# A change to a kernel

A Trainium2 kernel in Tile for eight cores. Each change is traced through the code before it is run; then its result is given, and at the end why.

## The inputs

From the reference program:

~~~python
kernel_name = 'mk_decoder_postln_d1_seqx_r4_0be323'
~~~

The reference program's inputs, by name, type and shape, before any split over the cores:

~~~text
x: bfloat16 [16, 256, 256]
ctx_1024: bfloat16 [16, 256, 256]
L0_attn_A: bfloat16 [256]
L0_attn_B: bfloat16 [256, 256]
L0_attn_W: bfloat16 [256, 256]
L0_attn_b: bfloat16 [256]
L0_xattn_Wq: bfloat16 [256, 256]
L0_xattn_bq: bfloat16 [256]
L0_xattn_Wk: bfloat16 [256, 256]
L0_xattn_bk: bfloat16 [256]
L0_xattn_Wv: bfloat16 [256, 256]
L0_xattn_bv: bfloat16 [256]
L0_xattn_Wo: bfloat16 [256, 256]
L0_xattn_bo: bfloat16 [256]
L0_ffn_router_w1: bfloat16 [256, 128]
L0_ffn_router_w2: bfloat16 [128, 16]
L0_ffn_w1: bfloat16 [16, 256, 512]
L0_ffn_w2: bfloat16 [16, 256, 512]
L0_ffn_w3: bfloat16 [16, 512, 256]
~~~

## The kernel

This version passes the check below.

~~~python
import numpy as np
import ml_dtypes
from contextlib import ExitStack
from types import SimpleNamespace
import concourse.bass as bass
from concourse import mybir
F32 = mybir.dt.float32
BF16 = mybir.dt.bfloat16
I32 = mybir.dt.int32
ACT = mybir.ActivationFunctionType
ALU = mybir.AluOpType
PSUM = bass.MemoryType.PSUM
WIN = 50
QW = 178
NPM = 5
def input_shard_spec():
    ax = ("core_a", "core_b", "hbm")
    return {"x": (ax, None, None), "ctx_1024": (ax, None, None)}
def _consts():
    pos = np.arange(256, dtype=np.float64)
    inv = 1.0 / 10000.0 ** (np.arange(0, 16, 2) / 16.0)
    fr = pos[None, :] * np.concatenate([inv, inv])[:, None]
    sgn = np.where(np.arange(16) < 8, -1.0, 1.0)[:, None]
    cos, sin = np.cos(fr), np.sin(fr) * sgn
    tabq = np.tile(np.concatenate([cos, sin], 0) / 4.0, (4, 1))
    tabkc = np.tile(cos, (8, 1))
    tabks = np.tile(sin, (8, 1))
    k = np.arange(128)[:, None]
    q = np.arange(256)[None, :]
    m0 = (np.abs(q - k) <= WIN).astype(np.float64)
    m1 = (np.abs(q - k - 128) <= WIN).astype(np.float64)
    ex = np.zeros((128, 2, 128))
    for hf in range(2):
        for j in range(4):
            for i in range(32):
                ex[(hf * 4 + j) * 16 + i % 16, hf, j * 32 + i] = 1
    iota = np.tile(np.arange(256)[None, :], (128, 1))
    parts = [np.eye(128), tabq, tabkc, tabks, m0, m1, ex.reshape(128, 256), iota]
    return np.concatenate(parts, 1).astype(ml_dtypes.bfloat16)
def _body(kx, safe):
    with ExitStack() as st:
        tc, nc, ins, out = kx.tc, kx.tc.nc, kx.ins, kx.out
        cb, cf, ti = kx.cb, kx.cf, kx.ti
        PE, DVE, SC, GP = nc.tensor, nc.vector, nc.scalar, nc.gpsimd
        cp = st.enter_context(tc.tile_pool(name="cp", bufs=1))
        wp = st.enter_context(tc.tile_pool(name="wp", bufs=1))
        rp = st.enter_context(tc.tile_pool(name="rp", bufs=2))
        psB = st.enter_context(tc.tile_pool(name="psB", bufs=2, space=PSUM))
        psC = st.enter_context(tc.tile_pool(name="psC", bufs=1, space=PSUM))
        est = ExitStack()
        ps = SimpleNamespace(E=est.enter_context(tc.tile_pool(name="psE", bufs=4, space=PSUM, reuse_waits="tile")))
        def pA2():
            return ps.A.tile([128, 1024], F32, tag="A", name="psA2")
        def pA(dt=F32):
            if ps.E is None:
                v = pA2()[:, 0:512]
            else:
                v = ps.E.tile([128, 512], F32, tag="E", name="psE1")[:]
            return v if dt == F32 else v.bitcast(BF16)
        def pB(dt=F32):
            t = psB.tile([128, 512], F32, tag="B", name="psB1")
            return t[:] if dt == F32 else t[:].bitcast(BF16)
        cd = psC.tile([128, 1024], F32, name="cd")
        def pD(dt=F32):
            v = cd[:, 512:1024]
            return v if dt == F32 else v.bitcast(BF16)
        cbt = cp.tile([128, 1920], BF16, name="cbt")
        def shared(tag, nm, kb=4):
            return cp.tile([128, kb * 512], BF16, tag=tag, name=nm)
        s5 = shared("S5", "xcn")
        xn = s5[:, 0:1024].rearrange("p (a b) -> p a b", a=4)
        cn = s5[:, 1024:2048].rearrange("p (a b) -> p a b", a=4)
        wn = {}
        s1 = shared("S1", "wn1")
        s3 = shared("S3", "wn2")
        s2 = shared("S2", "wtr")
        s4 = shared("S4", "xcT")
        s6 = shared("S6", "vaug")
        s7 = shared("S7", "kqcat", 9)
        def part(t, i, a=2):
            return t[:, i * 512:(i + 1) * 512].rearrange("p (a b) -> p a b", a=a)
        for i, n in enumerate(("L0_attn_B", "L0_attn_W", "L0_xattn_Wq", "L0_xattn_Wk")):
            wn[n] = part(s1, i)
        for i, n in enumerate(("L0_xattn_Wv", "L0_xattn_Wo")):
            wn[n] = part(s3, i)
        rows = cp.tile([1, 6, 256], BF16, name="rows")
        cft = cp.tile([128, 130], F32, name="cft")
        tit = cp.tile([64, 128], I32, name="tit")
        rw1 = cp.tile([128, 2, 128], BF16, name="rw1")
        rw2 = cp.tile([128, 16], BF16, name="rw2")
        def wload(eng, n):
            eng.dma_start(out=wn[n], in_=ins[n][:, :].rearrange("(j p) f -> p j f", p=128))
        def xload(b):
            nc.sync.dma_start(out=xn[:, 2 * b:2 * b + 2, :], in_=ins["x"][b].rearrange("(h p) d -> p h d", p=128))
        xload(0)
        nc.scalar.dma_start(out=cbt[:, 0:128], in_=cb[:, 0:128])
        wload(nc.sync, "L0_attn_B")
        nc.scalar.dma_start(out=cn, in_=ins["ctx_1024"][:, :, :].rearrange("b (h p) d -> p (b h) d", p=128))
        for i, n in enumerate(("L0_attn_A", "L0_xattn_bk", "L0_attn_b", "L0_xattn_bq", "L0_xattn_bv", "L0_xattn_bo")):
            nc.gpsimd.dma_start(out=rows[0:1, i, :], in_=ins[n][:].rearrange("(o d) -> o d", o=1))
        wload(nc.sync, "L0_attn_W")
        xload(1)
        wload(nc.scalar, "L0_xattn_Wk")
        wload(nc.sync, "L0_xattn_Wq")
        nc.scalar.dma_start(out=cbt[:, 128:], in_=cb[:, 128:])
        wload(nc.sync, "L0_xattn_Wv")
        nc.sync.dma_start(out=cft[:], in_=cf[:, :])
        wload(nc.sync, "L0_xattn_Wo")
        nc.sync.dma_start(out=rw1[:], in_=ins["L0_ffn_router_w1"][:, :].rearrange("(j p) f -> p j f", p=128))
        nc.sync.dma_start(out=rw2[:], in_=ins["L0_ffn_router_w2"][:, :])
        nc.sync.dma_start(out=tit[:], in_=ti[:, :])
        wg = []
        for g in range(4):
            wt = wp.tile([128, 12288], BF16, name=f"wt{g}")
            v = (wt[:, 0:4096].rearrange("p (e j f) -> p e j f", e=4, j=2),
                 wt[:, 4096:8192].rearrange("p (e j f) -> p e j f", e=4, j=2),
                 wt[:, 8192:12288].rearrange("p (e j f) -> p e j f", e=4, j=4))
            wg.append(v)
            for t, n in zip(v, ("L0_ffn_w1", "L0_ffn_w2", "L0_ffn_w3")):
                nc.sync.dma_start(out=t, in_=ins[n][g * 4:(g + 1) * 4].rearrange("e (j p) f -> p e j f", p=128))
        o = 128
        ident = cbt[:, 0:128]
        tabq = cbt[:, o:o + 256]; o += 256
        tabkc = cbt[:, o:o + 256]; o += 256
        tabks = cbt[:, o:o + 256]; o += 256
        mask = cbt[:, o:o + 512]; o += 512
        expand = cbt[:, o:o + 256]; o += 256
        iota = cbt[:, o:o + 256]
        identf = cft[:, 0:128]
        ones = cp.tile([1, 256], BF16, name="ones")
        DVE.memset(ones[:], 1.0)
        onec = cp.tile([128, 1], BF16, name="onec")
        DVE.memset(onec[:], 1.0)
        mhalf = cp.tile([128, 2], F32, name="mhalf")
        DVE.memset(mhalf[:], -0.5)
        vaug = s6[:].rearrange("p (a h i) -> p a h i", a=4, i=32)
        DVE.memset(vaug[:, :, :, 16:17], 1.0)
        rw2f = cp.tile([128, 32], F32, name="rw2f")
        DVE.memset(rw2f[:], 0.0)
        nb = cp.tile([64, 2], F32, name="nb")
        DVE.memset(nb[:], 0.0)
        pms = []
        def warm(n):
            wz = pms[0][:, 0:512]
            for _ in range(n):
                PE.matmul(cd[:, 0:512], wz[:, 0:128], wz, start=True, stop=True)
        for i in range(NPM):
            pm = cp.tile([128, 1336], BF16, name=f"pm{i}")
            pms.append(pm)
            if i == 0:
                DVE.memset(pm[:, 0:512], 0.0)
            DVE.memset(pm[:].rearrange("p (u x) -> p u x", u=2)[:, :, QW:334], 0.0)
        xT = s4[:, 0:1024].rearrange("p (a b) -> p a b", a=2)
        cT = s4[:, 1024:2048].rearrange("p (a b) -> p a b", a=2)
        def tr_act(src, dst, b, cpy, pool=None):
            p = (pool or pA)(BF16)
            for d in range(2):
                for t in range(2):
                    PE.transpose(p[:, d * 256 + t * 128:d * 256 + (t + 1) * 128], src[:, b * 2 + t, d * 128:(d + 1) * 128], ident)
            cpy(dst[:, :, b * 256:(b + 1) * 256], p[:, 0:512].rearrange("p (d t) -> p d t", d=2))
        def tr_w(n):
            p = pA(BF16)
            for k in range(2):
                for j in range(2):
                    PE.transpose(p[:, k * 256 + j * 128:k * 256 + (j + 1) * 128], wn[n][:, j, k * 128:(k + 1) * 128], ident)
            return p[:, 0:512]
        flat = lambda t: t.rearrange("p a b -> p (a b)")
        BT = part(s2, 0)
        WT = part(s2, 1)
        cols = cp.tile([128, 10], F32, name="cols")
        bperm = cp.tile([1, 16, 32], BF16, name="bperm")
        bks = cp.tile([1, 16, 16], BF16, name="bks")
        def acols():
            pcol = pD()
            PE.matmul(pcol[:, 0:1], rows[:, 0, 0:128], ones[0:1, 0:1], start=True, stop=True)
            PE.matmul(pcol[:, 1:2], rows[:, 0, 128:256], ones[0:1, 0:1], start=True, stop=True)
            DVE.tensor_copy(cols[:, 0:2], pcol[:, 0:2])
        hT = cp.tile([128, 2, 512], BF16, name="hT")
        def ssm_u(b):
            cs = slice(b * 256, (b + 1) * 256)
            pu = pB()
            for n in range(2):
                for k in range(2):
                    PE.matmul(pu[:, n * 256:(n + 1) * 256], BT[:, k, n * 128:(n + 1) * 128], xT[:, k, cs], start=(k == 0), stop=(k == 1))
            return pu
        def scan(b, pu, ns=(0, 1)):
            cs = slice(b * 256, (b + 1) * 256)
            for n in ns:
                DVE.tensor_tensor_scan(hT[:, n, cs], cols[:, n:n + 1].broadcast_to([128, 256]),
                                       pu[:, n * 256:(n + 1) * 256], 0.0, ALU.mult, ALU.add)
        def rstd_of(mv, nm):
            ve = rp.tile([128, 2], F32, name="ve" + nm, tag="ve")
            r = rp.tile([128, 2], F32, name="rstd" + nm, tag="rstd")
            GP.tensor_scalar(ve[:], mv[:, :, 1], 1e-5, None, ALU.add)
            GP.tensor_tensor(r[:], ve[:], mhalf[:], ALU.pow)
            return r
        x1t = cp.tile([128, 1024], F32, tag="S8", name="x1")
        x1 = x1t[:].rearrange("p (a b) -> p a b", a=4)
        x1T = cp.tile([128, 2, 512], BF16, name="x1T")
        def ln1_a(b):
            py = pB()
            for h in range(2):
                t = 2 * b + h
                pys = py[:, h * 256:(h + 1) * 256]
                PE.matmul(pys, ones[0:1, 0:128], rows[0:1, 2, :], start=(h == 0), stop=False, skip_group_check=True)
                PE.matmul(pys, ident, xn[:, t, :], start=False, stop=False, skip_group_check=True)
            return py
        def ln1_b(b, py):
            mv = rp.tile([128, 2, 2], F32, name="mv1", tag="mv")
            for n in range(2):
                for h in range(2):
                    t = 2 * b + h
                    PE.matmul(py[:, h * 256:(h + 1) * 256], hT[:, n, t * 128:(t + 1) * 128], WT[:, n, :], start=False, stop=(n == 1), skip_group_check=True)
            for h in range(2):
                bs = rp.tile([128, 6], F32, name="bs", tag="bs", bufs=4)
                DVE.bn_stats(bs[:], py[:, h * 256:(h + 1) * 256])
                DVE.bn_aggr(mv[:, h, :], bs[:])
            return py, mv, rstd_of(mv, "1")
        def ln1_x(b, py, mv, r):
            for h in range(2):
                DVE.tensor_scalar(x1[:, 2 * b + h, :], py[:, h * 256:(h + 1) * 256], mv[:, h, 0:1], r[:, h:h + 1], ALU.subtract, ALU.mult)
        def ln1_c(b):
            pt = pB()
            for h in range(2):
                for d in range(2):
                    PE.transpose(pt[:, d * 256 + h * 128:d * 256 + (h + 1) * 128], x1[:, 2 * b + h, d * 128:(d + 1) * 128], identf)
            SC.copy(x1T[:, :, b * 256:(b + 1) * 256], pt.rearrange("p (d t) -> p d t", d=2))
        wkA = s2[:, 1024:1536].rearrange("p (k h i) -> p k h i", k=2, i=16)
        wkB = s2[:, 1536:2048].rearrange("p (k h i) -> p k h i", k=2, i=16)
        wq = cp.tile([128, 2, 16, 32], BF16, name="wq")
        wvT = part(s3, 2)
        woT = part(s3, 3)
        kr = cp.tile([128, 2, 512], BF16, name="kr")
        kcat = s7[:, 0:2048].rearrange("p (a b) -> p a b", a=4)
        qcat = s7[:, 2048:4096].rearrange("p (a b) -> p a b", a=4)
        def prep_k():
            hv = lambda i: rows[:, i, :].rearrange("o (h i) -> o h i", i=16)
            GP.tensor_copy(bks[:, :, 0:8], hv(1)[:, :, 8:16])
            GP.tensor_copy(bks[:, :, 8:16], hv(1)[:, :, 0:8])
            GP.tensor_copy(bperm[:, :, 0:16], hv(3))
            GP.tensor_copy(bperm[:, :, 16:24], hv(3)[:, :, 8:16])
            GP.tensor_copy(bperm[:, :, 24:32], hv(3)[:, :, 0:8])
            srcs = [bperm[:].rearrange("o h i -> o (h i)")[:, g * 128:(g + 1) * 128] for g in range(4)]
            srcs += [rows[:, 1, 0:128], rows[:, 1, 128:256]]
            srcs += [bks[:].rearrange("o h i -> o (h i)")[:, g * 128:(g + 1) * 128] for g in range(2)]
            return srcs
        def kqcols(srcs):
            pc = pD()
            for i, s in enumerate(srcs):
                PE.matmul(pc[:, i:i + 1], s, ones[0:1, 0:1], start=True, stop=True)
            DVE.tensor_copy(cols[:, 2:10], pc[:, 0:8])
        def prep_wk():
            pv = tr_w("L0_xattn_Wk").rearrange("p (k h i) -> p k h i", k=2, i=16)
            SC.copy(wkA, pv)
            SC.copy(wkB[:, :, :, 0:8], pv[:, :, :, 8:16])
            SC.copy(wkB[:, :, :, 8:16], pv[:, :, :, 0:8])
        def prep_q():
            pv = tr_w("L0_xattn_Wq").rearrange("p (k h i) -> p k h i", k=2, i=16)
            SC.copy(wq[:, :, :, 0:16], pv)
            SC.copy(wq[:, :, :, 16:24], pv[:, :, :, 8:16])
            SC.copy(wq[:, :, :, 24:32], pv[:, :, :, 0:8])
        def kproj(b, m):
            cs = slice(b * 256, (b + 1) * 256)
            p = pB() if b else pA()
            for i, wk in enumerate((wkA, wkB)):
                for k in range(2):
                    PE.matmul(p[:, i * 256:(i + 1) * 256], wk[:, k].rearrange("p h i -> p (h i)")[:, m * 128:(m + 1) * 128], cT[:, k, cs], start=(k == 0), stop=(k == 1))
            return p
        def kstt(b, m, p):
            cs = slice(b * 256, (b + 1) * 256)
            t1 = rp.tile([128, 256], BF16, name="t1", tag="t1")
            t2 = rp.tile([128, 256], BF16, name="t2", tag="t2")
            DVE.scalar_tensor_tensor(t1[:], p[:, 0:256], cols[:, 6 + m:7 + m], tabkc, ALU.add, ALU.mult)
            DVE.scalar_tensor_tensor(t2[:], p[:, 256:512], cols[:, 8 + m:9 + m], tabks, ALU.add, ALU.mult)
            DVE.tensor_tensor(kr[:, m, cs], t1[:], t2[:], ALU.add)
        def kexp(b, gg):
            cs = slice(b * 256, (b + 1) * 256)
            p = pB() if b else pA()
            for i in range(2):
                PE.matmul(p[:, i * 256:(i + 1) * 256], expand[:, i * 128:(i + 1) * 128], kr[:, gg, cs], start=True, stop=True)
            SC.copy(kcat[:, gg * 2:gg * 2 + 2, cs], p.rearrange("p (g t) -> p g t", g=2))
        def vproj(b):
            p = pB() if b else pA()
            for h in range(2):
                t = 2 * b + h
                ps = p[:, h * 256:(h + 1) * 256]
                for k in range(2):
                    PE.matmul(ps, cT[:, k, t * 128:(t + 1) * 128], wvT[:, k, :], start=(k == 0), stop=False)
                PE.matmul(ps, ones[0:1, 0:128], rows[0:1, 4, :], start=False, stop=True)
            SC.copy(vaug[:, 2 * b:2 * b + 2, :, 0:16], p.rearrange("p (t h i) -> p t h i", t=2, i=16))
        def qproj(b, gg):
            cs = slice(b * 256, (b + 1) * 256)
            p = pB()
            for i in range(2):
                g = gg * 2 + i
                for k in range(2):
                    PE.matmul(p[:, i * 256:(i + 1) * 256], wq[:, k, g * 4:(g + 1) * 4, :].rearrange("p h i -> p (h i)"), x1T[:, k, cs], start=(k == 0), stop=(k == 1))
            return p
        def qstt(b, gg, p):
            cs = slice(b * 256, (b + 1) * 256)
            for i in range(2):
                g = gg * 2 + i
                DVE.scalar_tensor_tensor(qcat[:, g, cs], p[:, i * 256:(i + 1) * 256], cols[:, 2 + g:3 + g], tabq, ALU.add, ALU.mult)
        attnT = cp.tile([128, 2, 512], BF16, name="attnT")
        pmi = [0]
        mband = bass.AP(tensor=mask.tensor, offset=mask.offset, ap=[mask.ap[0], [0, 2], [334, 2], [1, QW]])
        recs = cp.tile([128, 4, 16], F32, name="recs")
        mneg = cp.tile([128, 512], BF16, name="mneg")
        GP.tensor_scalar(mneg[:], mask, -1.0, 1e9, ALU.add, ALU.mult)
        mnegb = bass.AP(tensor=mneg[:].tensor, offset=mneg[:].offset, ap=[mneg[:].ap[0], [334, 2], [1, QW]])
        if safe:
            mbias = cp.tile([128, 512], F32, name="mbias")
            DVE.tensor_scalar(mbias[:], mask, -1.0, 1e9, ALU.add, ALU.mult)
        def safe_pm(b, i):
            pm = pms[pmi[0] % NPM]
            pmi[0] += 1
            c = b * 256
            for u in range(2):
                j = (i % 2) * 2 + u
                r = slice(32 * j, 32 * j + 32)
                for qt in range(2):
                    S = pA()
                    PE.matmul(S[:, 0:256], qcat[r, i // 2, c + qt * 128:c + (qt + 1) * 128], kcat[r, i // 2, c:c + 256], start=True, stop=True)
                    sm = rp.tile([128, 256], F32, name="sm", tag="th", bufs=1)
                    mx = rp.tile([128, 1], F32, name="mx", tag="mx")
                    e = rp.tile([128, 256], BF16, name="e", tag="t1")
                    DVE.tensor_tensor(sm[:], S[:, 0:256], mbias[:, qt * 256:(qt + 1) * 256], ALU.add)
                    DVE.tensor_reduce(mx[:], sm[:], mybir.AxisListType.X, ALU.max)
                    DVE.tensor_scalar(mx[:], mx[:], -1.0, None, ALU.mult)
                    SC.activation(e[:], sm[:], ACT.Exp, bias=mx[:, 0:1])
                    pt = pA(BF16)
                    for kt in range(2):
                        PE.transpose(pt[:, kt * 128:(kt + 1) * 128], e[:, kt * 128:(kt + 1) * 128], ident)
                    DVE.tensor_copy(pm[:, u * 668:u * 668 + 512].rearrange("p (k x) -> p k x", k=2)[:, :, qt * 128:(qt + 1) * 128],
                                    pt[:, 0:256].rearrange("p (k x) -> p k x", k=2))
            return pm
        pvb = {}
        def attn(b):
            c = b * 256
            pvs = pvb[b] = [pB(), pB()] if b else [cd[:, 0:512], cd[:, 512:1024]]
            blk = lambda t, w: t.rearrange("p (k w) -> p k w", w=w)[:, :, 0:QW]
            def scores(i):
                sc = pA2()[:]
                if b:
                    for u in range(2):
                        PE.matmul(sc[:, u * 512:(u + 1) * 512].rearrange("p (k w) -> p k w", k=2)[:, :, 0:QW], ident, mnegb,
                                  start=True, stop=False, skip_group_check=True)
                for kt in range(2):
                    for u in range(2):
                        j = (i % 2) * 2 + u
                        r = slice(32 * j, 32 * j + 32)
                        PE.matmul(sc[:, u * 512 + kt * 256:u * 512 + kt * 256 + QW], kcat[r, i // 2, c + kt * 128:c + (kt + 1) * 128],
                                  qcat[r, i // 2, c + 78 * kt:c + 78 * kt + QW], start=(b == 0), stop=True, skip_group_check=True)
                return sc
            def softm(sc):
                pm = pms[pmi[0] % NPM]
                pmi[0] += 1
                v = blk(pm[:], 334)
                SC.activation(v, blk(sc, 256), ACT.Exp)
                if not b:
                    v4 = v.rearrange("p (u k) w -> p u k w", u=2)
                    DVE.tensor_tensor(v4, v4, mband, ALU.mult)
                return pm
            def pv(i, pm):
                for u in range(2):
                    h = i * 2 + u
                    for qt in range(2):
                        for kt in range(2):
                            o_ = u * 668 + kt * 256 + qt * 128
                            PE.matmul(pvs[qt][:, h * 32:h * 32 + 17], pm[:, o_:o_ + 128],
                                      vaug[:, b * 2 + kt, h, 0:17], start=(kt == 0), stop=(kt == 1))
            pl = []
            for i in range(8):
                pl.append(safe_pm(b, i) if safe else softm(scores(i)))
                if i >= 2:
                    pv(i - 2, pl[i - 2])
                if i < 7:
                    yield
            pv(6, pl[6])
            pv(7, pl[7])
            yield
        def norm(b):
            c = b * 256
            pvs = pvb[b]
            p = pD(BF16) if b else cd[:, 0:512].bitcast(BF16)
            for qt in range(2):
                rec = recs[:, b * 2 + qt, :]
                at = rp.tile([128, 256], BF16, name="at", tag="at")
                v = pvs[qt].rearrange("p (h w) -> p h w", w=32)
                DVE.reciprocal(rec, v[:, :, 16])
                DVE.tensor_tensor(at[:].rearrange("p (h w) -> p h w", w=16), v[:, :, 0:16],
                                  rec.rearrange("p (h o) -> p h o", o=1).broadcast_to([128, 16, 16]), ALU.mult)
                for d in range(2):
                    PE.transpose(p[:, d * 256 + qt * 128:d * 256 + (qt + 1) * 128], at[:, d * 128:(d + 1) * 128], ident)
            SC.copy(attnT[:, :, c:c + 256], p[:, 0:512].rearrange("p (d t) -> p d t", d=2))
        x2 = cp.tile([128, 4, 256], F32, name="x2")
        x2b = cp.tile([128, 4, 256], BF16, name="x2b")
        def post_a(b):
            x2p = rp.tile([128, 2, 256], F32, name="x2p", tag="x2p")
            mv = rp.tile([128, 2, 2], F32, name="mv2", tag="mv")
            p = pD()
            for h in range(2):
                PE.matmul(p[:, h * 256:(h + 1) * 256], ones[0:1, 0:128], rows[0:1, 5, :], start=(h == 0), stop=False, skip_group_check=True)
            for h in range(2):
                t = 2 * b + h
                for d in range(2):
                    PE.matmul(p[:, h * 256:(h + 1) * 256], attnT[:, d, t * 128:(t + 1) * 128], woT[:, d, :], start=False, stop=(d == 1), skip_group_check=True)
            bss = []
            for h in range(2):
                t = 2 * b + h
                DVE.tensor_tensor(x2p[:, h, :], p[:, h * 256:(h + 1) * 256], x1[:, t, :], ALU.add)
                bs = rp.tile([128, 6], F32, name="bs", tag="bs", bufs=4)
                bss.append(bs)
                if h:
                    DVE.bn_stats(bss[0][:], x2p[:, 0, :])
            DVE.bn_stats(bss[1][:], x2p[:, 1, :])
            for h in range(2):
                DVE.bn_aggr(mv[:, h, :], bss[h][:])
            return x2p, mv, rstd_of(mv, "2")
        def post_b(b, x2p, mv, r):
            for h in range(2):
                t = 2 * b + h
                DVE.tensor_scalar(x2[:, t, :], x2p[:, h, :], mv[:, h, 0:1], r[:, h:h + 1], ALU.subtract, ALU.mult)
                GP.tensor_copy(x2b[:, t, :], x2[:, t, :])
            pt = pD()
            for h in range(2):
                for d in range(2):
                    PE.transpose(pt[:, d * 256 + h * 128:d * 256 + (h + 1) * 128], x2[:, 2 * b + h, d * 128:(d + 1) * 128], identf)
            hi = rp.tile([128, 512], BF16, name="hi", tag="hi")
            SC.copy(hi[:], pt)
            return pt, hi
        def post_c(b, pt, hi):
            lo = rp.tile([128, 512], BF16, name="lo", tag="lo")
            DVE.tensor_tensor(lo[:], pt, hi[:], ALU.subtract)
            return hi, lo
        def router_a(b, hi, lo):
            ph = pD()
            for i, t in enumerate((hi, lo)):
                for k in range(2):
                    PE.matmul(ph[:, 0:256], rw1[:, k, :], t[:, k * 256:(k + 1) * 256], start=(i == 0 and k == 0), stop=(i == 1 and k == 1))
            th = rp.tile([128, 256], F32, name="th", tag="th", bufs=1)
            SC.activation(th[:], ph[:, 0:256], ACT.Tanh, scale=0.5)
            return ph, th
        def router_b(b, ph, th):
            sh = rp.tile([128, 256], F32, name="sh", tag="sh", bufs=1)
            DVE.scalar_tensor_tensor(sh[:], th[:], 1.0, ph[:, 0:256], ALU.add, ALU.mult)
            pl = pD()
            for hf in range(2):
                PE.matmul(pl[hf * 32:hf * 32 + 32, 0:128], rw2f[:], sh[:, hf * 128:(hf + 1) * 128], start=True, stop=True)
            return pl
        def topk(b, pl):
            lv = rp.tile([64, 192], F32, name="lv", tag="lv")
            lw = rp.tile([64, 128], F32, name="lw", tag="lw")
            tk[b] = lv
            DVE.scalar_tensor_tensor(lv[:, 0:128].bitcast(I32), pl[0:64, 0:128].bitcast(I32), -256, tit[:], ALU.bitwise_and, ALU.bitwise_or)
            cur = lv[:, 0:128]
            for r in range(8):
                v = lv[:, 128 + 8 * r:136 + 8 * r]
                DVE.max(v, cur)
                if r < 7:
                    DVE.match_replace(lw[:], v, cur, -3.0e38)
                    cur = lw[:]
                yield
        tk = {}
        def merge(b):
            lv = tk[b]
            M = rp.tile([16, 64], F32, name="M", tag="M")
            h1 = lv[32:48, 128:192]
            rev = bass.AP(tensor=h1.tensor, offset=h1.offset + 63, ap=[h1.ap[0], [-1, 64]])
            DVE.tensor_tensor(M[:], lv[0:16, 128:192], rev, ALU.max)
            ii = rp.tile([16, 64], I32, name="ii", tag="ii")
            idx = rp.tile([16, 64], BF16, name="idx", tag="idx")
            DVE.tensor_scalar(ii[:], M[:].bitcast(I32), 255, None, ALU.bitwise_and)
            DVE.tensor_copy(idx[:], ii[:])
            return M, idx
        def weights(b, M):
            lv = tk[b]
            sc = -0.5 if b else -1.0
            mx = rp.tile([16, 1], F32, name="mx", tag="mx1")
            DVE.tensor_tensor(mx[:], lv[0:16, 128:129], lv[32:48, 128:129], ALU.max)
            DVE.tensor_scalar(nb[0:16, b:b + 1], mx[:], sc, None, ALU.mult)
            DVE.tensor_scalar(nb[32:48, b:b + 1], mx[:], sc, None, ALU.mult)
            eL = rp.tile([64, 128], F32, name="eL", tag="eL", bufs=1)
            eM = rp.tile([16, 64], F32, name="eM", tag="eM", bufs=1)
            fn = ACT.Tanh if b else ACT.Exp
            SC.activation(eM[:], M[:], fn, bias=nb[0:16, b:b + 1], scale=-sc)
            SC.activation(eL[:], lv[:, 0:128], fn, bias=nb[:, b:b + 1], scale=-sc)
            if b:
                dL = rp.tile([64, 128], F32, name="dL", tag="dL", bufs=1)
                for t, n in ((eM, 16), (eL, 64)):
                    d = dL[0:n, 0:t[:].shape[1]]
                    DVE.tensor_scalar(d, t[:], -1.0, 1.0, ALU.mult, ALU.add)
                    DVE.reciprocal(d, d)
                    DVE.scalar_tensor_tensor(t[:], t[:], 1.0, d, ALU.add, ALU.mult)
            Z = rp.tile([64, 1], F32, name="Z", tag="Z")
            S = rp.tile([16, 2], F32, name="S", tag="S")
            DVE.tensor_reduce(S[:, 0:1], eM[:], mybir.AxisListType.X, ALU.add)
            DVE.tensor_reduce(Z[:], eL[:], mybir.AxisListType.X, ALU.add)
            DVE.tensor_tensor(S[:, 1:2], Z[0:16, :], Z[32:48, :], ALU.add)
            DVE.scalar_tensor_tensor(S[:, 0:1], S[:, 1:2], 1e-9, S[:, 0:1], ALU.mult, ALU.add)
            DVE.reciprocal(S[:, 0:1], S[:, 0:1])
            wv = rp.tile([16, 64], BF16, name="wv", tag="wv")
            DVE.tensor_scalar(wv[:], eM[:], S[:, 0:1], None, ALU.mult)
            return wv
        XTs, PTs = [], []
        Zl = []
        Ps = {}
        def gather_a(b, idx, eg):
            if eg == 0:
                XTs.append(shared("S1" if b == 0 else "S3", f"XT{b}")[:].rearrange("p (d e c) -> p d e c", d=2, e=16))
                Ps[b] = shared("S5", f"P{b}")[:].rearrange("p (d e c) -> p d e c", d=2, e=16)
            P = Ps[b]
            pi = pD()
            for e in range(8):
                ee = eg * 8 + e
                PE.matmul(pi[:, e * 64:(e + 1) * 64], ident[0:16, ee:ee + 1].broadcast_to([16, 128]), idx[:], start=True, stop=True)
            ib = rp.tile([128, 512], BF16, name="ib", tag="ib", bufs=2)
            SC.copy(ib[:], pi)
            for hf in range(2):
                DVE.tensor_scalar(P[:, hf, eg * 8:(eg + 1) * 8, :].rearrange("p e c -> p (e c)"), ib[:], cft[:, 128 + hf:129 + hf], None, ALU.is_equal)
        def gather_b(b, eg, cps):
            P, XT = Ps[b], XTs[b]
            if b == 0:
                pa = pA2()
            for dt in range(2):
                pg = pB() if b else pa[:, dt * 512:(dt + 1) * 512]
                for hf in range(2):
                    PE.matmul(pg, x2b[:, b * 2 + hf, dt * 128:(dt + 1) * 128],
                              P[:, hf, eg * 8:(eg + 1) * 8, :].rearrange("p e c -> p (e c)"), start=(hf == 0), stop=(hf == 1))
                cps[dt](XT[:, dt, eg * 8:(eg + 1) * 8, :].rearrange("p e c -> p (e c)"), pg)
        def pt_cols(b, idx, wv):
            pc = pD()
            for i, t in enumerate((idx, wv)):
                for par in range(2):
                    PE.matmul(pc[par * 64:(par + 1) * 64, i * 8:(i + 1) * 8], t[:], ident[0:16, par:16:2], start=True, stop=True)
            wc = rp.tile([128, 16], F32, name="wc", tag="wc")
            DVE.tensor_copy(wc[:], pc[:, 0:16])
            PTt = cp.tile([128, 1024], F32, tag="S8", name="PT1")[:].bitcast(BF16) if b else shared("S4", "PT0")[:]
            PTs.append(PTt.rearrange("p (e c) -> p e c", e=8))
            return wc
        def pt_build(b, wc, p_, eng):
            eng.tensor_scalar(PTs[b][:, p_, :], iota, wc[:, p_:p_ + 1], wc[:, 8 + p_:9 + p_], ALU.is_equal, ALU.mult)
        def ffn(b, hooks):
            XT = XTs[b]
            acc = cd[:, 0:512]
            Zt = shared("S6", f"Z{b}")[:].rearrange("p (e c) -> p e c", e=8)
            hhs = {}
            def combine(p_):
                for hf in range(2):
                    PE.matmul(acc[:, hf * 256:(hf + 1) * 256], PTs[b][:, p_, hf * 128:(hf + 1) * 128], Zt[:, p_],
                              start=(p_ == 0 and hf == 0), stop=(p_ == 7), skip_group_check=True)
            def gv(p_):
                w1, w2, w3 = wg[p_ // 2]
                pa = pA2()
                pg, pv = pa[:, 0:512], pa[:, 512:1024]
                for w, pp in ((w1, pg), (w2, pv)):
                    for i in range(2):
                        e = 2 * p_ + i
                        for ft in range(4):
                            for dt in range(2):
                                PE.matmul(pp[:, i * 256 + ft * 64:i * 256 + (ft + 1) * 64], w[:, e % 4, dt, ft * 128:(ft + 1) * 128], XT[:, dt, e, :],
                                          start=(dt == 0), stop=(dt == 1))
                sg = rp.tile([128, 512], BF16, name="sg", tag="sg", bufs=3)
                SC.activation(sg[:], pg, ACT.Silu)
                hh = hhs[p_] = rp.tile([128, 8, 64], BF16, name="hh", tag="hh", bufs=3)
                DVE.tensor_tensor(hh[:].rearrange("p a b -> p (a b)"), pv, sg[:], ALU.mult)
            def yz(p_):
                w3, hh = wg[p_ // 2][2], hhs[p_]
                py = pB()
                for ft in range(4):
                    for i in range(2):
                        e = 2 * p_ + i
                        PE.matmul(py[i * 64:(i + 1) * 64, 0:256], hh[:, i * 4 + ft, :], w3[:, e % 4, ft, :], start=(ft == 0), stop=(ft == 3))
                SC.copy(Zt[:, p_], py[:, 0:256])
            for p_ in range(8):
                gv(p_)
                if p_ >= 1:
                    yz(p_ - 1)
                if p_ >= 2:
                    combine(p_ - 2)
                for h in hooks.get(p_, ()):
                    h()
            yz(7)
            combine(6)
            combine(7)
            return acc
        def tail(b, acc):
            chk = b == 0 and not safe
            W = 514 if chk else 512
            fin = cp.tile([128, W], BF16, name=f"fin{b}")
            if chk:
                ok = rp.tile([128, 64], F32, name="ok", tag="ok")
                okc = rp.tile([128, 1], F32, name="okc", tag="okc")
                sf = recs[:].rearrange("p a b -> p (a b)")
                DVE.tensor_scalar(ok[:], sf, 1e25, None, ALU.is_lt)
                DVE.scalar_tensor_tensor(ok[:], sf, 1e-30, ok[:], ALU.is_gt, ALU.mult)
                DVE.tensor_reduce(okc[:], ok[:], mybir.AxisListType.X, ALU.min)
                DVE.tensor_copy(fin[:, 512:514], okc[:, 0:1].broadcast_to([128, 2]))
            x3p = rp.tile([128, 2, 256], F32, name="x3p", tag="x2p")
            mv = rp.tile([128, 2, 2], F32, name="mv3", tag="mv")
            for h in range(2):
                DVE.tensor_tensor(x3p[:, h, :], acc[:, h * 256:(h + 1) * 256], x2[:, 2 * b + h, :], ALU.add)
                bs = rp.tile([128, 6], F32, name="bs", tag="bs", bufs=4)
                DVE.bn_stats(bs[:], x3p[:, h, :])
                DVE.bn_aggr(mv[:, h, :], bs[:])
            r = rstd_of(mv, "3")
            for h in range(2):
                DVE.tensor_scalar(fin[:, h * 256:(h + 1) * 256], x3p[:, h, :], mv[:, h, 0:1], r[:, h:h + 1], ALU.subtract, ALU.mult)
            evt = shared("S7", "every0", 9) if b == 0 else wp.tile([128, 12288], BF16, tag="wt0", name="every1")
            ev = evt[:, 0:8 * W].rearrange("p (r f) -> p r f", r=8)
            with tc.collective(replica_groups=[list(range(8))], shared_outs=[ev], sems=1) as cc:
                (recv,) = cc.sems
                cc.remote_dma_broadcast_einops(ev, fin[:], remote_sem=recv, repeat="R p f -> S p R f")
                cc.wait_inc(recv, 16, acquire=[ev])
            for h, eng in ((0, nc.sync), (1, nc.scalar if b else nc.sync)):
                eng.dma_start(out=out[:, :, :].rearrange("(r b) (h p) d -> b h p r d", r=8, p=128)[b, h],
                              in_=ev[:, :, h * 256:(h + 1) * 256])
            return ev
        def check(ev):
            okr = rp.tile([128, 1], BF16, name="okr", tag="okr")
            DVE.tensor_reduce(okr[:], ev[:, :, 512], mybir.AxisListType.X, ALU.min)
            po = pD()
            PE.matmul(po[0:1, 0:1], okr[:], onec[:], start=True, stop=True)
            DVE.tensor_copy(kx.okn[:], po[0:1, 0:1])
        E = mybir.EngineType
        st.enter_context(tc.manual_schedule(engines={E.PE, E.Activation, E.DVE}))
        step = lambda g: next(g, None)
        warm(5)
        tr_act(xn, xT, 0, DVE.tensor_copy)
        warm(2)
        DVE.tensor_copy(flat(BT), tr_w("L0_attn_B"))
        acols()
        pu = ssm_u(0)
        SC.copy(flat(WT), tr_w("L0_attn_W"))
        tr_act(cn, cT, 0, SC.copy)
        scan(0, pu)
        py = ln1_a(0)
        srcs = prep_k()
        prep_wk()
        l0 = ln1_b(0, py)
        kqcols(srcs)
        kp0 = kproj(0, 0)
        prep_q()
        kp1 = kproj(0, 1)
        kstt(0, 0, kp0)
        ln1_x(0, *l0)
        SC.copy(flat(wvT), tr_w("L0_xattn_Wv"))
        kexp(0, 0)
        ln1_c(0)
        kstt(0, 1, kp1)
        vproj(0)
        tr_act(xn, xT, 1, DVE.tensor_copy)
        q0 = qproj(0, 0)
        q1 = qproj(0, 1)
        kexp(0, 1)
        qstt(0, 0, q0)
        tr_act(cn, cT, 1, DVE.tensor_copy)
        qstt(0, 1, q1)
        pu = ssm_u(1)
        pw = tr_w("L0_xattn_Wo")
        DVE.tensor_copy(flat(woT), pw)
        est.close()
        ps.E = None
        ps.A = st.enter_context(tc.tile_pool(name="psA", bufs=2, space=PSUM, reuse_waits="tile"))
        DVE.tensor_scalar(rw2f[:, 0:16], rw2[:], 0.5, None, ALU.mult)
        g = attn(0)
        step(g)
        step(g)
        scan(1, pu, (0,))
        step(g)
        scan(1, pu, (1,))
        step(g)
        py = ln1_a(1)
        step(g)
        l1 = ln1_b(1, py)
        step(g)
        step(g)
        step(g)
        kp0 = kproj(1, 0)
        norm(0)
        ln1_x(1, *l1)
        ln1_c(1)
        pa0 = post_a(0)
        kstt(1, 0, kp0)
        kp1 = kproj(1, 1)
        pb0 = post_b(0, *pa0)
        kexp(1, 0)
        kstt(1, 1, kp1)
        pc0 = post_c(0, *pb0)
        ra0 = router_a(0, *pc0)
        q0 = qproj(1, 0)
        kexp(1, 1)
        rb0 = router_b(0, *ra0)
        qstt(1, 0, q0)
        q1 = qproj(1, 1)
        tkg = topk(0, rb0)
        step(tkg)
        qstt(1, 1, q1)
        vproj(1)
        g = attn(1)
        for i in range(6):
            step(g)
            step(tkg)
        step(tkg)
        step(tkg)
        M, idx = merge(0)
        gather_a(0, idx, 0)
        step(g)
        gather_a(0, idx, 1)
        step(g)
        gather_b(0, 0, (SC.copy, DVE.tensor_copy))
        norm(1)
        gather_b(0, 1, (SC.copy, DVE.tensor_copy))
        wv = weights(0, M)
        wc0 = pt_cols(0, idx, wv)
        pt_build(0, wc0, 0, DVE)
        pt_build(0, wc0, 1, DVE)
        V = SimpleNamespace()
        def h0():
            V.pa = post_a(1)
            for p_ in range(2, 5):
                pt_build(0, wc0, p_, DVE)
        def h1():
            V.pb = post_b(1, *V.pa)
            for p_ in range(5, 8):
                pt_build(0, wc0, p_, DVE)
        def h2():
            V.ra = router_a(1, *post_c(1, *V.pb))
        def h3():
            V.tk = topk(1, router_b(1, *V.ra))
            step(V.tk)
        def rounds(n):
            def f():
                for _ in range(n):
                    step(V.tk)
            return f
        def h5():
            V.M, V.idx = merge(1)
            gather_a(1, V.idx, 0)
        def h6():
            gather_b(1, 0, (SC.copy, SC.copy))
            gather_a(1, V.idx, 1)
        def h7():
            gather_b(1, 1, (SC.copy, SC.copy))
        acc = ffn(0, {0: [h0], 1: [h1], 2: [h2], 3: [h3, rounds(2)], 4: [rounds(4)], 5: [rounds(1), h5], 6: [h6], 7: [h7]})
        ev0 = tail(0, acc)
        wv = weights(1, V.M)
        wc1 = pt_cols(1, V.idx, wv)
        for p_ in range(8):
            pt_build(1, wc1, p_, GP)
        acc = ffn(1, {})
        tail(1, acc)
        if not safe:
            check(ev0)
def kernel(tc, ins, outs):
    nc = tc.nc
    cb_np = _consts()
    cb = nc.inline_tensor(cb_np, name="cb")
    cf_np = np.zeros((128, 130), np.float32)
    cf_np[:, :128] = np.eye(128)
    cf_np[:, 128] = np.arange(128)
    cf_np[:, 129] = np.arange(128) + 128
    cf = nc.inline_tensor(cf_np, name="cf")
    ti = nc.inline_tensor((np.arange(128, dtype=np.int32)[None, :] + 128 * (np.arange(64, dtype=np.int32)[:, None] >= 32)).astype(np.int32), name="ti")
    kx = SimpleNamespace(tc=tc, ins=ins, out=outs[0], cb=cb, cf=cf, ti=ti)
    with tc.tile_pool(name="gp", bufs=1) as gp:
        kx.okn = gp.tile([1, 1], I32, name="okn")
        _body(kx, False)
        n = nc.values_load(kx.okn[:], min_val=0, max_val=128)
        with tc.If(n < 128, preferred_fallthrough_block=False):
            _body(kx, True)
~~~

## The check

Each version is built for the chip and then run in the instruction-level simulator with its race detector on. The run must end, and the outputs must be finite and agree with the reference within bounds. A version can fail by a data race, a semaphore race, a deadlock, NaN or inf, wrong values, a read of memory that it has not written, or a refusal by the build. The simulator fills memory that was never written with NaN and refuses most reads of bytes that still belong to an earlier tile. Tile gives a tile its slot at its first write; tiles of one tag take their slots in the order in which the code first writes them, while other ready work may be reordered; a deadlock over slots is found when the kernel is built.

## Change 1, to the kernel above

~~~diff
--- before.py
+++ after.py
@@ -140,10 +140,10 @@
         nb = cp.tile([64, 2], F32, name="nb")
         DVE.memset(nb[:], 0.0)
         pms = []
-        def warm(n):
-            wz = pms[0][:, 0:512]
+        def warm(n, dst=None, src=None):
+            wz = cbt[:, 128:640] if src is None else src
             for _ in range(n):
-                PE.matmul(cd[:, 0:512], wz[:, 0:128], wz, start=True, stop=True)
+                PE.matmul(cd[:, 0:512] if dst is None else dst, wz[:, 0:128], wz, start=True, stop=True, skip_group_check=True)
         for i in range(NPM):
             pm = cp.tile([128, 1336], BF16, name=f"pm{i}")
             pms.append(pm)
@@ -158,8 +158,8 @@
                 for t in range(2):
                     PE.transpose(p[:, d * 256 + t * 128:d * 256 + (t + 1) * 128], src[:, b * 2 + t, d * 128:(d + 1) * 128], ident)
             cpy(dst[:, :, b * 256:(b + 1) * 256], p[:, 0:512].rearrange("p (d t) -> p d t", d=2))
-        def tr_w(n):
-            p = pA(BF16)
+        def tr_w(n, pool=None):
+            p = (pool or pA)(BF16)
             for k in range(2):
                 for j in range(2):
                     PE.transpose(p[:, k * 256 + j * 128:k * 256 + (j + 1) * 128], wn[n][:, j, k * 128:(k + 1) * 128], ident)
@@ -321,7 +321,7 @@
                 for qt in range(2):
                     S = pA()
                     PE.matmul(S[:, 0:256], qcat[r, i // 2, c + qt * 128:c + (qt + 1) * 128], kcat[r, i // 2, c:c + 256], start=True, stop=True)
-                    sm = rp.tile([128, 256], F32, name="sm", tag="th", bufs=1)
+                    sm = rp.tile([128, 256], F32, name="sm", tag="smx", bufs=1)
                     mx = rp.tile([128, 1], F32, name="mx", tag="mx")
                     e = rp.tile([128, 256], BF16, name="e", tag="t1")
                     DVE.tensor_tensor(sm[:], S[:, 0:256], mbias[:, qt * 256:(qt + 1) * 256], ALU.add)
@@ -341,6 +341,7 @@
             blk = lambda t, w: t.rearrange("p (k w) -> p k w", w=w)[:, :, 0:QW]
             def scores(i):
                 sc = pA2()[:]
+                warm(1, sc[:, 0:512])
                 if b:
                     for u in range(2):
                         PE.matmul(sc[:, u * 512:(u + 1) * 512].rearrange("p (k w) -> p k w", k=2)[:, :, 0:QW], ident, mnegb,
@@ -625,15 +626,17 @@
         E = mybir.EngineType
         st.enter_context(tc.manual_schedule(engines={E.PE, E.Activation, E.DVE}))
         step = lambda g: next(g, None)
-        warm(5)
+        wz0 = pms[0][:, 0:512]
+        warm(5, None, wz0)
         tr_act(xn, xT, 0, DVE.tensor_copy)
-        warm(2)
+        warm(2, None, wz0)
         DVE.tensor_copy(flat(BT), tr_w("L0_attn_B"))
         acols()
         pu = ssm_u(0)
         SC.copy(flat(WT), tr_w("L0_attn_W"))
         tr_act(cn, cT, 0, SC.copy)
         scan(0, pu)
+        tr_act(xn, xT, 1, DVE.tensor_copy)
         py = ln1_a(0)
         srcs = prep_k()
         prep_wk()
@@ -644,60 +647,62 @@
         kp1 = kproj(0, 1)
         kstt(0, 0, kp0)
         ln1_x(0, *l0)
-        SC.copy(flat(wvT), tr_w("L0_xattn_Wv"))
         kexp(0, 0)
+        pw = tr_w("L0_xattn_Wv")
         ln1_c(0)
+        SC.copy(flat(wvT), pw)
         kstt(0, 1, kp1)
-        vproj(0)
-        tr_act(xn, xT, 1, DVE.tensor_copy)
         q0 = qproj(0, 0)
         q1 = qproj(0, 1)
+        qstt(0, 0, q0)
         kexp(0, 1)
-        qstt(0, 0, q0)
-        tr_act(cn, cT, 1, DVE.tensor_copy)
+        vproj(0)
+        tr_act(cn, cT, 1, SC.copy)
         qstt(0, 1, q1)
         pu = ssm_u(1)
-        pw = tr_w("L0_xattn_Wo")
-        DVE.tensor_copy(flat(woT), pw)
         est.close()
         ps.E = None
         ps.A = st.enter_context(tc.tile_pool(name="psA", bufs=2, space=PSUM, reuse_waits="tile"))
+        g = attn(0)
+        step(g)
+        step(g)
+        scan(1, pu, (0,))
+        step(g)
+        scan(1, pu, (1,))
+        DVE.tensor_copy(flat(woT), tr_w("L0_xattn_Wo", pB))
+        step(g)
         DVE.tensor_scalar(rw2f[:, 0:16], rw2[:], 0.5, None, ALU.mult)
-        g = attn(0)
-        step(g)
-        step(g)
-        scan(1, pu, (0,))
-        step(g)
-        scan(1, pu, (1,))
         step(g)
         py = ln1_a(1)
+        kp0 = kproj(1, 0)
+        kstt(1, 0, kp0)
+        step(g)
+        step(g)
         step(g)
         l1 = ln1_b(1, py)
-        step(g)
-        step(g)
-        step(g)
-        kp0 = kproj(1, 0)
         norm(0)
+        kp1 = kproj(1, 1)
         ln1_x(1, *l1)
+        pa0 = post_a(0)
         ln1_c(1)
-        pa0 = post_a(0)
-        kstt(1, 0, kp0)
-        kp1 = kproj(1, 1)
+        kstt(1, 1, kp1)
+        kexp(1, 0)
+        q0 = qproj(1, 0)
+        warm(4)
+        qstt(1, 0, q0)
         pb0 = post_b(0, *pa0)
-        kexp(1, 0)
-        kstt(1, 1, kp1)
+        q1 = qproj(1, 1)
+        kexp(1, 1)
+        vproj(1)
+        warm(3)
         pc0 = post_c(0, *pb0)
+        qstt(1, 1, q1)
+        g = attn(1)
+        step(g)
         ra0 = router_a(0, *pc0)
-        q0 = qproj(1, 0)
-        kexp(1, 1)
+        step(g)
         rb0 = router_b(0, *ra0)
-        qstt(1, 0, q0)
-        q1 = qproj(1, 1)
         tkg = topk(0, rb0)
-        step(tkg)
-        qstt(1, 1, q1)
-        vproj(1)
-        g = attn(1)
         for i in range(6):
             step(g)
             step(tkg)
@@ -705,12 +710,11 @@
         step(tkg)
         M, idx = merge(0)
         gather_a(0, idx, 0)
-        step(g)
+        warm(2)
         gather_a(0, idx, 1)
-        step(g)
         gather_b(0, 0, (SC.copy, DVE.tensor_copy))
+        gather_b(0, 1, (SC.copy, DVE.tensor_copy))
         norm(1)
-        gather_b(0, 1, (SC.copy, DVE.tensor_copy))
         wv = weights(0, M)
         wc0 = pt_cols(0, idx, wv)
         pt_build(0, wc0, 0, DVE)
~~~

### Trace

1. Hunks in order.
 - `warm` gains `dst`, `src` and `skip_group_check`; its default source becomes `cbt[:, 128:640]`.
 - `tr_w` gains `pool`.
 - `sm` moves from tag "th" to "smx".
 - `scores` gains `warm(1, sc[:, 0:512])` (psA).
 - The first warms take `wz0`; the transpose of x batch 1 moves ahead of `ln1_a(0)`.
 - The Wv transpose, `qstt(0,0)` and `vproj(0)` are reordered, and the cT copy moves from DVE to SC (psE, psB).
 - Wo moves behind `est.close()` into psB.
 - `kproj(1,0)`, `kstt`, `post_a`, `kexp`, `qproj`, `vproj(1)` and the router move around `attn(0)` and `attn(1)`.
 - Warms on `cd[:, 0:512]` are added; `norm(1)` moves behind both `gather_b(0, ...)` calls.

2. `warm` operands. The stationary operand is `cbt[:, 128:256]` and the moving one is 512 bf16 columns, giving 512 fp32, one bank. The bytes come from `cbt[:, 128:] <- cb[:, 128:]`, a DMA issued earlier in the code, and are finite cos/sin tables. The opening calls pass `wz0`, zeroed by the `i == 0` memset of columns 0:512. Every source is written before it is read.

3. Does the warm in `scores` spoil the sums? For b=0, each score matmul has `start=(b == 0)`, so it overwrites its 178 columns. For b=1, the `mnegb` matmul with `start=True` clears bank 0's bits and rewrites columns 0:178 and 256:434; the `start=False` scores then add to that. `softm` reads only those columns through `blk`. The warm's remains at 178:256 and 434:512 are never read.

 The warm spans 128 rows, and for b=0 the next write to the bank is a 32-row tile. The Trainium skill's PSUM page warns of different row tiles of one tiling mode in one bank. A full-array matmul shares row groups with every row tile, and matmuls start and complete in program order, so this pair is not two disjoint row tiles. No collision follows from it.

4. `cd[:, 0:512]` during live data. `attn(0)` keeps its sums in both halves of `cd`. The default-destination warms come after `norm(0)`: `warm(4)` and `warm(3)` are before `attn(1)`, whose sums are in psB. `norm(0)`'s last use of that half is `SC.copy(attnT...)`, and Tile tracks the write-after-read. `warm(2)` sits between gathers that use `pD`, the other bank. `ffn(0)` opens `acc` with `start` at `p_ == 0 and hf == 0`, which clears the bits left by warming; hf=1 then overwrites. Correct values result.

5. Is `pD` used while `attn(0)` owns `cd[:, 512:1024]`? Between its first `pv` and `norm(0)` stand `scan`, `tr_w(..., pB)`, `ln1_a`, `kproj(1,0)` (pB because b=1), `kstt` and `ln1_b`. None calls `pD`. `post_a(0)` follows `norm(0)`.

6. Generator trips. `attn(0)` needs 8 steps: 2+1+1+1+3 = 8 before `norm(0)`. `attn(1)` gets 1+1+6 = 8. `topk` yields 8 times; it had 1+6+2 = 9 steps and now has 6+2 = 8. Trip 1 does the pack and r=0, trip 8 does r=7's `DVE.max`. All 64 maxima exist before `merge(0)`.

7. psE, four slots, in first-write order: x0, B, W, c0, x1, Wk, kp0, Wq, kp1, kexp00, Wv, kexp01, v0, c1. x1 needs x0's DVE copy, already ahead on DVE. kp1 is held until `kstt(0,1)`; kexp00 and Wv can take the slots of Wk (SC copies) and kp0 (`kstt(0,0)`). v0 comes after `kstt(0,1)` in the code, and its `wvT` is copied earlier on SC. No PE write waits on later PE work.

8. psB, two slots: pu0, py0, x1T0, q0, q1, pu1, Wo, py1, kp0, kp1, x1T1, kexp10, q0', q1', kexp11, v1, then the two pvs of `attn(1)`.
 - Wo needs q1's slot, freed by `qstt(0,1)` earlier.
 - py1 needs pu1, whose two scans precede it.
 - kp0 needs Wo's DVE copy; kp1 needs `kstt(1,0)`, placed earlier, while py1 remains open.
 - x1T1 needs `ln1_x(1)`, which precedes it.

 The suspicious one is v1: `qstt(1,1,q1)` now comes after `vproj(1)` and `post_c`. If v1 takes kexp11's slot, it waits only for the SC copy ahead of it. If it takes q1's, DVE must reach `qstt` past `post_c`; that needs `pt` (PE transposes before v1) and `hi` (SC copy before kexp11's). No cycle on either choice. The pvs are first written at i=2, after everything is released, and no `pB` occurs until `norm(1)`, since `gather_b(0, ...)` uses `pA2`.

9. Router inside `attn(1)`. `ph` and `th` live across `step(g)`. In the fast body that step touches psA and `pm` only. In the safe body `sm` under tag "th", `bufs=1`, would be first written while `th` still awaits `router_b`; tag "smx" removes that cycle. The safe step calls no `pD`.

10. Space of the safe body, bytes per partition rounded to 32: cp 83936 (with `mbias` 2048, five `pm` at 2688); rp 28608 including the new 1024; wp 98304; gp 32. The total is 210880 against about 212,800, leaving about 1,900. The fast body lacks `mbias` and "smx" and is smaller.

11. Data order. `kexp(1,0)` follows `kstt(1,0)`; `kexp(1,1)` follows `kstt(1,1)`; `qproj(1,*)` follows `ln1_c(1)`; `attn(1)` follows both `qstt(1,*)` and `vproj(1)`. `woT` is written before `post_a(0)`. `mv`, `rstd` and `x2p` hold at most two live tiles. py1's later `start=False` matmuls are in a bank that kp0 does not touch. Each read still has its producer ahead of it.

12. Weighing: no fault was met. The riskiest new access is the warm into `sc` ahead of accumulating scores, closed by the `mnegb` matmul's `start=True`; next is v1's slot, closed by the kexp11 copy. The slim SBUF margin remains as residual doubt. The forecast is a pass.

Verdict before the run: it passes the check (chance of passing: 85 in 100).

### Result

The version passed the check.

## Why change 1 passed

A near version deadlocked:

~~~text
concourse.bass_interp.DeadlockException: Deadlock detected!
Tile every0_1427 (needed by I-1429, InstRemoteDMABroadcastHostgenTriggerAnt from kernel.py::612) is waiting for a slot of tag 'S7' of pool 'cp' (bufs=1); all of that tag's slots are held by kqcat_124.
If the tiles on a line above must be live at the same time, raise bufs= for their tag or give some of them another tag.
Core 0, ins I-382, BassTilePoolBoundary (release boundary of pool psE) from kernel.py::664 deadlocked waiting for instruction I-419, InstTensorCopy from kernel.py::672 to complete in instruction I-382
[cut]
~~~

From that version to this one:

~~~diff
--- before.py
+++ after.py
@@ -159,6 +159,6 @@
                     PE.transpose(p[:, d * 256 + t * 128:d * 256 + (t + 1) * 128], src[:, b * 2 + t, d * 128:(d + 1) * 128], ident)
             cpy(dst[:, :, b * 256:(b + 1) * 256], p[:, 0:512].rearrange("p (d t) -> p d t", d=2))
-        def tr_w(n):
-            p = pA(BF16)
+        def tr_w(n, pool=None):
+            p = (pool or pA)(BF16)
             for k in range(2):
                 for j in range(2):
@@ -322,5 +322,5 @@
                     S = pA()
                     PE.matmul(S[:, 0:256], qcat[r, i // 2, c + qt * 128:c + (qt + 1) * 128], kcat[r, i // 2, c:c + 256], start=True, stop=True)
-                    sm = rp.tile([128, 256], F32, name="sm", tag="th", bufs=1)
+                    sm = rp.tile([128, 256], F32, name="sm", tag="smx", bufs=1)
                     mx = rp.tile([128, 1], F32, name="mx", tag="mx")
                     e = rp.tile([128, 256], BF16, name="e", tag="t1")
@@ -645,5 +645,4 @@
         kp0 = kproj(0, 0)
         prep_q()
-        pu = ssm_u(1)
         kp1 = kproj(0, 1)
         kstt(0, 0, kp0)
@@ -661,5 +660,5 @@
         tr_act(cn, cT, 1, SC.copy)
         qstt(0, 1, q1)
-        pw = tr_w("L0_xattn_Wo")
+        pu = ssm_u(1)
         est.close()
         ps.E = None
@@ -670,6 +669,6 @@
         scan(1, pu, (0,))
         step(g)
-        DVE.tensor_copy(flat(woT), pw)
         scan(1, pu, (1,))
+        DVE.tensor_copy(flat(woT), tr_w("L0_xattn_Wo", pB))
         step(g)
         DVE.tensor_scalar(rw2f[:, 0:16], rw2[:], 0.5, None, ALU.mult)
~~~

The easiest place to break is the handover from psE to psA. PSUM has 8 banks: psB holds 2, `cd` holds 2, and psE's four one-bank slots fill the rest. psA's two 1024-column fp32 tiles also need 4, so `attn(0)`'s scores must use the banks that psE gives back.

The near version ran `pw = tr_w("L0_xattn_Wo")` before `est.close()`, so `pw` lay in psE. Its only reader, `DVE.tensor_copy(flat(woT), pw)`, came after three `step(g)`. Under `manual_schedule`, that DVE copy stands behind those steps' `v4` multiplies. They need scores in psA, hence psE's release, and the release needs the copy.

The message names the boundary edge: I-382, "release boundary of pool psE", waits for I-419, an InstTensorCopy. The hunk headers put `est.close()` at line 664 and the `woT` copy at line 672 of the near version, the two lines that the message gives; the other edges come from the code. The S7 line, `every0_1427` waiting on `kqcat_124`, is likely a consequence.

Here `tr_w("L0_xattn_Wo", pB)` puts the tile in psB, behind both scans. The place of `ssm_u(1)` and the tag "smx" differ too; the printed lines of the message name neither, and step 9 gives the separate reason for "smx". Every reader of a psE tile now stands before `est.close()`; the last is `tr_act(cn, cT, 1, SC.copy)`. The deciding rule, shown by the message, is that a pool's release waits for its tiles' readers.

The trace in hindsight. The forecast was right, but no step tested the psE release against psA's first write. Step 7's list does end with c1 and leaves Wo out, and step 8 places Wo in psB and shows its slot free. Together they hold the needed facts without naming the risk.

Step 4 is false in "default-destination warms come after `norm(0)`": `warm(5, None, wz0)` and `warm(2, None, wz0)` also write `cd[:, 0:512]`, before `attn(0)`. Those two are harmless, since no sums are held there yet.

Step 10's sum recounts to 210880 bytes, about 1,900 under the limit. The pass settles the open doubts on space and on v1's slot for the checker. It does not settle the chip, which was not run.

To carry over. When a PSUM pool is closed so that another can take its banks, check that every reader of the old pool's tiles stands ahead, on its engine, of work that needs the new pool.
